# A change to a kernel

A Trainium2 kernel in raw Bass. Each change is traced through the code before it is run; then its result is given, and at the end why.

## The inputs

From the reference program:

~~~python
kernel_name = 'mk_lm_tower_d2_tok_ids1024_r4_ea20c1'
~~~

The reference program's inputs, by name, type and shape:

~~~text
x: int32 [8, 512]
L0_tok_emb: float32 [8000, 256]
L0_tok_pos_emb: float32 [1024, 256]
L0_tok_A_diag: float32 [4, 64]
L0_tok_B: float32 [4, 256, 64]
L0_tok_C: float32 [4, 64, 256]
L0_tok_D: float32 [4, 256, 256]
L0_tok_w1: float32 [4, 256, 1024]
L0_tok_b1: float32 [4, 1024]
L0_tok_w2: float32 [4, 1024, 256]
L0_tok_b2: float32 [4, 256]
L0_tok_ln1_s: float32 [4, 256]
L0_tok_ln1_b: float32 [4, 256]
L0_tok_ln2_s: float32 [4, 256]
L0_tok_ln2_b: float32 [4, 256]
L0_tok_lnf_s: float32 [256]
L0_tok_lnf_b: float32 [256]
L0_attn_W_qkv: float32 [256, 768]
L0_attn_b_qkv: float32 [768]
L0_attn_W_out: float32 [256, 256]
L0_attn_b_out: float32 [256]
L0_ffn_norm_weight: float32 [256]
L0_ffn_gate_weight: bfloat16 [8, 256]
L0_ffn_gate_bias: bfloat16 [8]
L0_ffn_mlp1_weight: bfloat16 [8, 512, 256]
L0_ffn_mlp1_bias: bfloat16 [8, 512]
L0_ffn_mlp2_weight: bfloat16 [8, 256, 256]
L0_ffn_mlp2_bias: bfloat16 [8, 256]
L1_attn_Wq: float32 [256, 256]
L1_attn_Wk: float32 [256, 256]
L1_attn_Wv: float32 [256, 256]
L1_attn_Wo: float32 [256, 256]
L1_attn_bo: float32 [256]
L1_attn_w: float32 [16]
L1_attn_v: float32 [16]
L1_ffn_router_w: float32 [256, 16]
L1_ffn_router_bias: float32 [16]
L1_ffn_expert_gate_w: float32 [15, 256, 128]
L1_ffn_expert_up_w: float32 [15, 256, 128]
L1_ffn_expert_down_w: float32 [15, 128, 256]
L1_ffn_conv_w: float32 [128, 256, 3]
L1_ffn_shared_up_w: float32 [256, 128]
L1_ffn_shared_down_w: float32 [128, 256]
~~~

## The kernel

This version passes the check below. Parts that the changes do not touch are left out, as marked.

~~~python
import itertools
from contextlib import ExitStack
import concourse.bass as bass
from concourse import mybir
ALU = mybir.AluOpType
ACT = mybir.ActivationFunctionType
AX_X = mybir.AxisListType.X
F32 = mybir.dt.float32
BF16 = mybir.dt.bfloat16
I32 = mybir.dt.int32
U32 = mybir.dt.uint32
ds = bass.ds
P = 128
NB = 8
T = 512
TT = T // P
D = 256
DK = D // P
ROW = TT * D
EPS = 1e-5
def later(n):
    return not (isinstance(n, int) and n == 0)
class Shared:
    def __init__(self, nc, ctx):
        self.nc = nc
        self.x = ctx.enter_context(nc.sbuf_tensor("x", [P, NB * ROW], F32))
        self.ident = ctx.enter_context(nc.sbuf_tensor("ident", [P, P], F32))
# ... lines 28 to 40 left out
    def rows(self, b, t, n=1):
        return self.x[:, ds(b * ROW + t * D, n * D)]
# ... lines 43 to 52 left out
class Norm:
    def __init__(self, nc, ctx, stage_sem, name):
        def sem(n):
            return stage_sem(f"{name}_{n}")
        def sb(n, shape):
            return ctx.enter_context(nc.sbuf_tensor(f"{name}_{n}", shape, F32))
        self.stats = sb("stats", [P, TT, 6])
        self.mv = sb("mv", [P, TT, 2])
        self.var_eps = sb("var_eps", [P, TT])
        self.rstd = sb("rstd", [P, TT])
        self.stats_done = sem("stats_done")
        self.passed = sem("passed")
        self.mv_done = sem("mv_done")
        self.var_ready = sem("var_ready")
        self.rstd_ready = sem("rstd_ready")
    def vector_stats(self, dve, rows, n):
        for t in range(TT):
            last = dve.bn_stats(self.stats[:, t, :], rows(t))
        last.then_inc(self.stats_done, 1)
        dve.wait_ge(self.stats_done, n + 1).then_inc(self.passed, 1)
        for t in range(TT):
            last = dve.bn_aggr(self.mv[:, t, :], self.stats[:, t, :])
        last.then_inc(self.mv_done, 1)
        dve.wait_ge(self.mv_done, n + 1)
        dve.tensor_scalar(self.var_eps[:, :], self.mv[:, :, 1], EPS, None, ALU.add).then_inc(self.var_ready, 1)
# ... lines 78 to 80 left out
    def vector_apply(self, dve, out, rows, n):
        dve.wait_ge(self.rstd_ready, n + 1)
        for t in range(TT):
            last = dve.tensor_scalar(out(t), rows(t), self.mv[:, t, 0:1], self.rstd[:, t:t + 1],
                                     ALU.subtract, ALU.mult)
        return last
def transpose_tiles(pe, psum, src, ident):
    for k in range(DK):
        for t in range(TT):
            last = pe.transpose(psum(k)[:, t * P:(t + 1) * P], src(t)[:, k * P:(k + 1) * P], ident[:, :])
    return last
class Embedding:
    def __init__(self, nc, S, A, ctx, sem, psum_ids):
        def sb(name, shape, dt=F32):
            return ctx.enter_context(nc.sbuf_tensor(name, shape, dt))
        NT = NB * TT
        self.S, self.A, self.psum_ids = S, A, psum_ids
# ... lines 98 to 109 left out
        S = self.S
# ... lines 111 to 119 left out
        S = self.S
# ... lines 121 to 128 left out
    def vector_indices(self, dve):
        V, turned = self.A["L0_tok_emb"].shape[0], self.psum_ids[:, 0:NB * TT]
# ... lines 131 to 143 left out
def tower_stage(nc, S, A):
# ... lines 145 to 149 left out
    with ExitStack() as ctx:
        def sb(name, shape, dt=F32):
            return ctx.enter_context(nc.sbuf_tensor(name, shape, dt))
        sem = Semaphores(nc, ctx)
        def bank(name, shape):
            return ctx.enter_context(nc.psum_tensor(name, shape, F32))
# ... lines 156 to 176 left out
        psum_y = bank("psum_y", [P, 2, T])
        psum_o = bank("psum_o", [P, 2, T])
# ... lines 179 to 188 left out
        u_done, y_done = sem("u_done"), sem("y_done")
        state_ready, y_added = sem("state_ready"), sem("y_added")
        h_done = sem("h_done")
        hid_ready = sem("hid_ready")
        o_done = sem("o_done")
# ... lines 194 to 249 left out
        def _(pool):
            def add_b2(j):
                pool.wait_ge(xn2_ready, j + 1)
                pool.wait_ge(b2_loaded, 16 * ((j >> 3) + 1))
                xr = S.rows(j & 7, 0, TT).rearrange("p (t c) -> p t c", t=TT)
                pool.tensor_tensor(xr, xr, b2[:, :].unsqueeze(1).to_broadcast([P, TT, D]), ALU.add).then_inc(b2_added, 1)
            def step(j, more, more2):
                add_b2(j)
                if more2:
                    n1.pool_rstd(pool, S.minus_half, j + 2)
                if more:
                    n2.pool_rstd(pool, S.minus_half, j + 1)
# ... lines 262 to 274 left out
        def _(act):
# ... lines 276 to 278 left out
            def turn(j, parity):
                act.wait_ge(t1_done, j + 1)
                act.wait_ge(ln1_loaded, LOADED * ((j >> 3) + 1))
                for k in range(DK):
                    act.activation(xn1T[:, parity, k, :], psum_t[:, k, :], ACT.Identity,
                                   scale=ln1[:, 0, k:k + 1], bias=ln1[:, 1, k:k + 1]).then_inc(xn1T_ready, 1)
# ... lines 285 to 302 left out
            def step(j, parity, more, more2, w2_of=None, w1_of=None):
                if w2_of is not None:
                    high_w2(w2_of)
                act.wait_ge(b1_loaded, 16 * ((j >> 3) + 1))
                if later(j):
                    act.wait_ge(hid_lo, FM // 2 * j)
                for m in range(FM):
                    act.wait_ge(h_done, FM * j + m + 1)
                    act.activation(hid_s[:, 0, m, :], psum_h[:, m % 2, :], ACT.Gelu, bias=b1[:, m:m + 1])
                    act.activation(hid[:, m, :], psum_h[:, m % 2, :], ACT.Gelu, bias=b1[:, m:m + 1]).then_inc(hid_ready, 1)
                if more2:
                    turn(j + 2, parity)
                if w1_of is not None:
                    high_w1(w1_of)
                if more:
                    turn2(j + 1)
            high_w1(0)
            turn(0, 0)
            turn2(0)
            turn(1, 1)
            layers(act, step)
        @block.vector
        def _(dve):
            def norm1(j):
                rows = lambda t: S.rows(j & 7, t)
                n1.vector_stats(dve, rows, j)
                if later(j):
                    dve.wait_ge(t1_done, j)
                n1.vector_apply(dve, lambda t: xn1[:, t, :], rows, j).then_inc(xn1_ready, 1)
            def scan(j):
                dve.wait_ge(u_done, j + 1)
                dve.wait_ge(b_loaded, LOADED * ((j >> 3) + 1))
                dve.tensor_tensor_scan(state[:, :], decay[:, 0:1].to_broadcast([NS, T]), psum_y[0:NS, 0, :],
                                       0.0, ALU.mult, ALU.add).then_inc(state_ready, 1)
            def add_y(j):
                dve.wait_ge(y_done, j + 1)
                for half in range(2):
                    xr = S.rows(j & 7, 2 * half, 2)
                    last = dve.tensor_tensor(xr, psum_y[:, half, :], xr, ALU.add)
                last.then_inc(y_added, 1)
            def norm2_stats(j):
                dve.wait_ge(y_added, j + 1).then_inc(n2.passed, 1)
                n2.vector_stats(dve, lambda t: S.rows(j & 7, t), j)
            def norm2_apply(j):
                if later(j):
                    dve.wait_ge(t2_done, j)
                n2.vector_apply(dve, lambda t: xn2[:, t, :], lambda t: S.rows(j & 7, t), j).then_inc(xn2_ready, 1)
            def add_o(j, half):
                if half == 0:
                    dve.wait_ge(b2_added, j + 1)
                dve.wait_ge(o_done, 2 * j + half + 1)
                xr = S.rows(j & 7, 2 * half, 2)
                dve.tensor_tensor(xr, psum_o[:, half, :], xr, ALU.add).then_inc(o_added, 1)
                if half:
                    dve.wait_ge(o_added, 2 * j + 4).then_inc(n1.passed, 1)
            def low_w1(l):
                dve.wait_ge(w1_hi, l + 1)
                dve.tensor_tensor(w1_s[:, 1, :, :], w1[:, :, :], w1_s[:, 0, :, :].bitcast(F32), ALU.subtract).then_inc(w1_split, 1)
            def low_w2(l):
                dve.wait_ge(w2_hi, l + 1)
                dve.tensor_tensor(w2_s[:, 1, :, :], w2[:, :, :], w2_s[:, 0, :, :].bitcast(F32), ALU.subtract).then_inc(w2_split, 1)
            def low_xn2T(j):
                dve.wait_ge(xn2T_ready, DK * (j + 1))
                dve.tensor_tensor(xn2T_s[:, 1, :, :], xn2T[:, :, :], xn2T_s[:, 0, :, :].bitcast(F32), ALU.subtract).then_inc(xn2T_lo, 1)
            def low_hid(j, m):
                dve.wait_ge(hid_ready, 2 + FM * j + m + 2)
                dve.tensor_tensor(hid_s[:, 1, m:m + 2, :], hid[:, m:m + 2, :], hid_s[:, 0, m:m + 2, :].bitcast(F32),
                                  ALU.subtract).then_inc(hid_lo, 1)
            def step(j, parity, more, more2, w2_of=None, w1_of=None):
                if w2_of is not None:
                    low_w2(w2_of)
                if more2:
                    norm1(j + 2)
                low_hid(j, 0)
                if more:
                    scan(j + 1)
                low_hid(j, 2)
                low_hid(j, 4)
                if more:
                    add_y(j + 1)
                    norm2_stats(j + 1)
                low_hid(j, 6)
                if more:
                    norm2_apply(j + 1)
                if w1_of is not None:
                    low_w1(w1_of)
                add_o(j, 0)
                if more:
                    low_xn2T(j + 1)
                add_o(j, 1)
            dve.memset(n1.stats[:, :, :], 0.0).then_inc(o_added, 2)
# ... lines 394 to 401 left out
            add_y(0)
# ... lines 403 to 409 left out
            layers(dve, step)
        @block.tensor
        def _(pe):
            def turn1(j):
                pe.wait_ge(xn1_ready, j + 1)
                transpose_tiles(pe, lambda k: psum_t[:, k, :], lambda t: xn1[:, t, :], S.ident).then_inc(t1_done, 1)
            def turn2(j):
                pe.wait_ge(xn2_ready, j + 1)
                transpose_tiles(pe, lambda k: psum_t[:, k, :], lambda t: xn2[:, t, :], S.ident).then_inc(t2_done, 1)
            def ssm_in(j, parity):
                pe.wait_ge(xn1T_ready, DK * (j + 1))
                pe.wait_ge(b_loaded, LOADED * ((j >> 3) + 1))
                for k in range(DK):
                    mm = pe.matmul(psum_y[0:NS, 0, :], wb[:, k, :], xn1T[:, parity, k, :], start=(k == 0), stop=(k == DK - 1))
                mm.then_inc(u_done, 1)
            def ssm_out(j, parity):
                pe.wait_ge(state_ready, j + 1)
                pe.wait_ge(cd_loaded, LOADED * ((j >> 3) + 1))
                for t in range(TT):
                    tok = slice(t * P, (t + 1) * P)
                    out = psum_y[:, t // 2, (t % 2) * D:(t % 2 + 1) * D]
# ... lines 431 to 433 left out
                mm.then_inc(y_done, 1)
# ... lines 435 to 446 left out
            def mlp_out(j, t):
# ... lines 448 to 452 left out
                for n, (h_part, w_part) in enumerate(TERMS):
                    if t == 0 and n == 2:
                        pe.wait_ge(hid_lo, FM // 2 * (j + 1))
                    for m in range(FM):
                        mm = pe.matmul(psum_o[:, t // 2, (t % 2) * D:(t % 2 + 1) * D], hid_s[:, h_part, m, t * P:(t + 1) * P],
                                       w2_s[:, w_part, m, :], start=(n == 0 and m == 0), stop=(n == 2 and m == FM - 1))
                if t % 2:
                    mm.then_inc(o_done, 1)
            def step(j, parity, more, more2, w2_of=None, w1_of=None):
                mlp_in(j, range(FM // 2))
                if more:
                    pe.wait_ge(y_added, j + 1)
                    ssm_in(j + 1, 1 - parity)
                mlp_in(j, range(FM // 2, FM - 2))
                if more:
                    ssm_out(j + 1, 1 - parity)
                mlp_in(j, range(FM - 2, FM))
                if more2:
                    turn1(j + 2)
                mlp_out(j, 0)
                mlp_out(j, 1)
                if more:
                    if more2:
                        pe.wait_ge(xn1T_ready, DK * (j + 3))
                    turn2(j + 1)
                mlp_out(j, 2)
                mlp_out(j, 3)
            embedding.tensor_turn(pe)
            turn1(0)
            ssm_in(0, 0)
            ssm_out(0, 0)
            turn2(0)
            pe.wait_ge(xn2T_ready, DK)
            turn1(1)
            layers(pe, step)
def window_attention_stage(nc, S, A):
    HEADS, HD, WIN = 16, 16, 64
    HOP = WIN // 2
    NW = T // WIN
# ... lines 492 to 498 stand in the diff
        sem = Semaphores(nc, ctx, "wa_")
        def bank(name, shape):
            return ctx.enter_context(nc.psum_tensor(f"wa_{name}", shape, F32))
        wqkv = sb("wqkv", [P, DK, 3 * D])
        wout = sb("wout", [P, DK, D])
        b_qk = sb("b_qk", [P, 2 * D])
# ... lines 505 to 517 stand in the diff
        o_sb = sb("o_sb", [P, 2, 4, NW, HD])
        o_rows = sb("o_rows", [P, TT, D])
        oT = sb("oT", [P, DK, T])
        nf, na = Norm(nc, ctx, sem, "nf"), Norm(nc, ctx, sem, "na")
# ... lines 522 to 534 stand in the diff
        ot_done, oT_ready = sem("ot_done"), sem("oT_ready")
        y_done, b_added = sem("y_done"), sem("b_added")
        y_added = sem("y_added")
        passed = sem("passed")
        block = ctx.enter_context(nc.Block())
        def place(n, half):
# ... lines 541 to 561 stand in the diff
        def _(pool):
            pool.memset(mask[:, :], 0.0).then_inc(mask_step, 1)
            mg = mask[:, :].rearrange("p (g j) -> p g j", j=HD)
            pool.wait_ge(mask_step, 1)
            pool.affine_select(out=mg, in_=mg, compare_op=ALU.is_ge, fill=MASKED, base=0,
                               pattern=[[-HD, P // HD], [0, HD]], channel_multiplier=1).then_inc(mask_step, 1)
            pool.wait_ge(mask_step, 2)
            pool.affine_select(out=mg, in_=mg, compare_op=ALU.is_ge, fill=MASKED, base=HD - 1,
                               pattern=[[HD, P // HD], [0, HD]], channel_multiplier=-1).then_inc(mask_ready, 1)
            def add_row(row, b, wait, value, done):
                pool.wait_ge(wait, value).then_inc(passed, 1)
# ... lines 573 to 579 stand in the diff
                add_row(b_out, b, xn_ready, b + 1, b_added)
        @block.scalar
# ... lines 582 to 656 stand in the diff
                                      psum_o[:, half, :].rearrange("p (n w j) -> p n w j", n=NW, w=4),
                                      inv[:, half, :].unsqueeze(2).unsqueeze(3).to_broadcast([P, NW, 4, HD]),
                                      ALU.mult).then_inc(o_ready, 1)
            def add_y(b):
                dve.wait_ge(b_added, b + 1)
# ... lines 662 to 694 stand in the diff
                        mm = pe.transpose(psum_w[:, k, t * P:(t + 1) * P], xn[:, t, k * P:(k + 1) * P], S.ident[:, :])
                mm.then_inc(t_done, 1)
            def queries(b):
                pe.wait_ge(xnT_ready, 2 * b + 2)
                for i, first in enumerate((0, P, HOP, HOP + P)):
                    if i >= 2:
                        pe.wait_ge(qk_ready, 4 * b + i - 1)
                    for k in range(DK):
                        mm = pe.matmul(psum_w[:, i % 2, :], xnT[:, k, first:first + P], wqkv[:, k, 0:2 * D],
                                       start=(k == 0), stop=(k == DK - 1))
                    mm.then_inc(qk_done, 1)
            def values(b):
                pe.wait_ge(qk_ready, 4 * b + 4)
                for m in range(DK):
                    for k in range(DK):
                        mm = pe.matmul(psum_w[:, m, 0:USED], wqkv[:, k, 2 * D + m * P:2 * D + (m + 1) * P],
                                       xnT[:, k, 0:USED], start=(k == 0), stop=(k == DK - 1))
# ... lines 712 to 729 stand in the diff
                pe.wait_ge(pT_ready, b + 1)
                pe.wait_ge(vT_ready, 2 * b + 2)
                for half in range(2):
# ... lines 733 to 777 stand in the diff
    I = I2 // 2
    IK = I // P
    LIMIT = 7.0
    NE = E * NB
    with ExitStack() as ctx:
        def sb(name, shape, dt=F32):
            return ctx.enter_context(nc.sbuf_tensor(f"be_{name}", shape, dt))
        sem = Semaphores(nc, ctx, "be_")
        def bank(name, shape, dt=F32):
            return ctx.enter_context(nc.psum_tensor(f"be_{name}", shape, dt))
        w1_raw = sb("w1_raw", [P, E * IK * 2, D], BF16)
        w2_raw = sb("w2_raw", [P, E * DK, I], BF16)
        w1T = sb("w1T", [P, DK, E * IK * 2 * P], BF16)
        w2T = sb("w2T", [P, IK, E * D])
        gate_raw = sb("gate_raw", [E, D], BF16)
        gateT = sb("gateT", [P, DK, E], BF16)
        b1_raw, b1_f = sb("b1_raw", [E, I2], BF16), sb("b1_f", [E, I2])
        b1T = sb("b1T", [P, IK, 2, E])
        b2_raw, b2_f = sb("b2_raw", [E, D], BF16), sb("b2_f", [E, D])
        gb_raw, gb = sb("gb_raw", [P, E], BF16), sb("gb", [P, E])
        norm_w = sb("norm_w", [P, D])
        ident16 = sb("ident16", [P, P], BF16)
        lane_i, lane = sb("lane_i", [P, E], I32), sb("lane", [P, E])
        xc = sb("xc", [P, 2 * ROW], BF16)
        square = sb("square", [P, TT, D])
        sumsq = sb("sumsq", [P, TT])
        ms_eps, rms = sb("ms_eps", [P, TT]), sb("rms", [P, TT])
        normed = sb("normed", [P, TT, D], BF16)
        nT = sb("nT", [P, 2 * DK * T], BF16)
        logits16, logits = sb("logits16", [P, TT, E], BF16), sb("logits", [P, TT, E])
# ... lines 808 to 819 left out
        psum_o = bank("psum_o", [P, 2, T])
# ... lines 821 to 831 left out
        o_done, o_read = sem("o_done"), sem("o_read")
        out_step, passed = sem("out_step"), sem("passed")
        block = ctx.enter_context(nc.Block())
        def par(buf, b, n, at=0, size=None):
            return buf[:, ds((b & 1) * n + at, n if size is None else size)]
        @block.sync
        def _(sp):
            for e in range(E):
                for it in range(IK):
                    src = A["L0_ffn_mlp1_weight"][e].rearrange("(t p s) h -> t p s h", s=2, p=P)[it]
                    at = (e * IK + it) * 2
                    sp.dma_start(w1_raw[:, at:at + 2, :], src).then_inc(raw_loaded, 16)
            sp.dma_start(w2_raw[:, :, :], A["L0_ffn_mlp2_weight"].rearrange("e (t p) i -> p (e t) i", p=P)).then_inc(raw_loaded, 16)
            for to, frm in [(gate_raw[:, :], A["L0_ffn_gate_weight"]), (b1_raw[:, :], A["L0_ffn_mlp1_bias"]),
                            (b2_raw[:, :], A["L0_ffn_mlp2_bias"]),
                            (gb_raw[:, :], A["L0_ffn_gate_bias"].rearrange("(o n) -> o n", o=1).to_broadcast([P, E])),
                            (norm_w[:, :], A["L0_ffn_norm_weight"].rearrange("(o n) -> o n", o=1).to_broadcast([P, D]))]:
                sp.dma_start(to, frm).then_inc(raw_loaded, 16)
# ... lines 850 to 852 left out
        def _(pool):
            pool.iota(lane_i[:, :], pattern=[[1, E]], base=0, channel_multiplier=0).then_inc(lane_made, 1)
            def norms(b):
                nm.pool_rstd(pool, S.minus_half, b)
                pool.wait_ge(ms_ready, b + 1)
                pool.tensor_tensor(rms[:, :], ms_eps[:, :], S.minus_half[:, :], ALU.pow).then_inc(rms_ready, 1)
            with pool.Fori(0, NB) as b:
                norms(b)
        @block.scalar
        def _(act):
            def squares(b):
                act.wait_ge(xc_ready, b + 1)
                for t in range(TT):
                    last = act.activation(square[:, t, :], par(xc, b, ROW, t * D, D), ACT.Square, accum_out=sumsq[:, t:t + 1])
                last.then_inc(sumsq_ready, 1)
            def turned(b):
                act.wait_ge(t_done, b + 1)
                act.activation(par(nT, b, DK * T), psum_t[:, :, :].rearrange("p k n -> p (k n)"), ACT.Identity).then_inc(nT_ready, 1)
            def weights(b):
                act.wait_ge(gap_ready, b + 1)
                act.activation(wgt[:, 0, :], gap[:, :], ACT.Sigmoid)
                act.activation(wgt[:, 1, :], gap[:, :], ACT.Sigmoid, scale=-1.0).then_inc(wgt_ready, 1)
            def spread(b):
                act.wait_ge(combT_done, b + 1)
                act.activation(combT[:, :], psum_r[0:E, :], ACT.Identity).then_inc(combT_ready, 1)
# ... lines 878 to 883 left out
            turned(0)
            weights(0)
            spread(0)
            def sequence(b, more):
                with act.Fori(0, E // 2) as e:
                    gates(b, e)
                for e in range(E // 2, E):
                    if more and e == 5:
                        squares(b + 1)
                    if more and e == 6:
                        turned(b + 1)
                    if more and e == 7:
                        weights(b + 1)
                    gates(b, e)
                if more:
                    spread(b + 1)
            with act.Fori(0, NB - 1) as b:
# ... lines 901 to 903 left out
        def _(dve):
            dve.wait_ge(raw_loaded, RAW)
            dve.wait_ge(lane_made, 1)
            for to, frm in [(lane, lane_i), (b1_f, b1_raw), (b2_f, b2_raw), (gb, gb_raw), (ident16, S.ident)]:
                dve.tensor_copy(to[:, :], frm[:, :]).then_inc(cast_done, 1)
# ... lines 909 to 924 left out
            def layer_norm(b):
                rows = lambda t: S.rows(b, t)
                nm.vector_stats(dve, rows, b)
                nm.vector_apply(dve, lambda t: par(xc, b, ROW, t * D, D), rows, b).then_inc(xc_ready, 1)
            def rms_norm(b):
                dve.wait_ge(sumsq_ready, b + 1)
                dve.tensor_scalar(ms_eps[:, :], sumsq[:, :], 1.0 / D, EPS, ALU.mult, ALU.add).then_inc(ms_ready, 1)
                dve.wait_ge(rms_ready, b + 1).then_inc(passed, 1)
                for t in range(TT):
                    last = dve.scalar_tensor_tensor(normed[:, t, :], par(xc, b, ROW, t * D, D), rms[:, t:t + 1],
                                                    norm_w[:, :], ALU.mult, ALU.mult)
                last.then_inc(normed_ready, 1)
            R = 7
            def top_two(b):
                at = [R * b]
                def link(ins):
                    at[0] = at[0] + 1
                    ins.then_inc(route, 1)
                    dve.wait_ge(route, at[0]).then_inc(passed, 1)
                dve.wait_ge(logits_done, b + 1)
                link(dve.tensor_tensor(logits16[:, :, :], psum_r[:, 0:TT * E].rearrange("p (t e) -> p t e", t=TT),
                                       gb[:, :].unsqueeze(1).to_broadcast([P, TT, E]), ALU.add))
                link(dve.tensor_copy(logits[:, :, :], logits16[:, :, :]))
                for t in range(TT):
                    last = dve.max(best[:, t, :], logits[:, t, :])
                link(last)
                for t in range(TT):
                    last = dve.max_index(best_i[:, t, :], best[:, t, :], logits[:, t, :])
                dve.tensor_tensor(gap[:, :], best[:, :, 0], best[:, :, 1], ALU.subtract).then_inc(gap_ready, 1)
                link(last)
                link(dve.tensor_copy(pick[:, :, :], best_i[:, :, 0:2]))
                for c in range(2):
                    last = dve.tensor_tensor(hot[:, c, :, :], lane[:, :].unsqueeze(1).to_broadcast([P, TT, E]),
# ... lines 958 to 960 left out
                for c in range(2):
                    last = dve.tensor_tensor(hot[:, c, :, :], hot[:, c, :, :],
# ... lines 963 to 984 left out
            def gather(b, e):
# ... lines 986 to 988 left out
                for t in range(TT):
                    last = dve.scalar_tensor_tensor(acc[:, t, :], psum_o[:, t // 2, (t % 2) * D:(t % 2 + 1) * D],
# ... lines 991 to 1026 left out
        def _(pe):
# ... lines 1028 to 1045 left out
            for it in range(IK):
                for s in range(2):
                    src = b1_f[:, :].rearrange("e (t p s) -> e t s p", s=2, p=P)[:, it, s, :]
# ... lines 1049 to 1052 left out
            def turn(b):
                pe.wait_ge(normed_ready, b + 1)
                transpose_tiles(pe, lambda k: psum_t[:, k, :], lambda t: normed[:, t, :], ident16).then_inc(t_done, 1)
# ... lines 1056 to 1069 left out
            def bias(b):
# ... lines 1071 to 1119 left out
def relative_attention_stage(nc, S, A):
    H = A["L1_attn_w"].shape[0]
    HD = D // H
    HV = HD + 1
    SCALE = HD ** -0.5
    HEADS = NB * H
    QUAD = 4
    QUADS = H // QUAD
# ... lines 1128 to 1132 left out
    with ExitStack() as ctx:
        def sb(name, shape, dt=F32):
            return ctx.enter_context(nc.sbuf_tensor(f"ra_{name}", shape, dt))
        sem = Semaphores(nc, ctx, "ra_")
        def bank(name, shape):
            return ctx.enter_context(nc.psum_tensor(f"ra_{name}", shape, F32))
# ... lines 1139 to 1143 left out
        xn = sb("xn", [P, TT, D])
# ... lines 1145 to 1153 left out
        oT = sb("oT", [HV, 2, T])
# ... lines 1155 to 1160 left out
        scratch = nc.dram_tensor("ra_scratch", (NB, 2, QUADS, 2, 2, 2, HD, T), F32, kind="Internal").ap()
        psum_s = bank("psum_s", [P, TT, T])
        psum_p = bank("psum_p", [P, 2, T])
        psum_o = bank("psum_o", [P, T])
        psum_w = bank("psum_w", [P, T])
# ... lines 1166 to 1168 left out
        xn_ready, bo_added, ctx_copied = sem("xn_ready"), sem("bo_added"), sem("ctx_copied")
        w_done, w_free = sem("w_done"), sem("w_free")
        hi_ready, stored, st_loaded = sem("hi_ready"), sem("stored"), [sem("st_loaded0"), sem("st_loaded1")]
        s_done, z_ready = sem("s_done"), sem("z_ready")
        nm_ready, em_ready, exp_done = sem("nm_ready"), sem("em_ready"), sem("exp_done")
# ... lines 1174 to 1176 left out
        o_done, oT_ready, back_done = sem("o_done"), sem("oT_ready"), sem("back_done")
        inv_ready, ctx_done = sem("inv_ready"), sem("ctx_done")
        passed, vones = sem("passed"), sem("vones")
# ... lines 1180 to 1201 left out
        def _(sp):
# ... lines 1203 to 1213 left out
            def load(b, q, parity):
                if later(b) or q:
                    sp.wait_ge(s_done, TT * (b * H + q * QUAD + 2 * parity - 2))
                for s in range(2):
                    at = 64 * s
                    for st, qk, parts in ((q_st, 0, ((0, 2, 0), (2, 1, 0))), (k_st, 1, ((0, 1, 0), (1, 2, 0)))):
                        for row, n, part in parts:
                            dst = st[at + HD * row:at + HD * (row + n), parity, :]
                            src = scratch[ds(b, 1), qk, q, parity, s, part:part + n, :, :].rearrange("o c r n -> (o c r) n")
# ... lines 1223 to 1277 left out
        def _(act):
# ... lines 1279 to 1281 left out
            for h in range(H):
                act.activation(rhat[:, h * T:(h + 1) * T], dist[:, :], ACT.Sigmoid, scale=w_all[:, h:h + 1],
                               bias=minus_v[:, h:h + 1]).then_inc(r_sigmoid, 1)
# ... lines 1285 to 1298 left out
            def tick(b, i):
# ... lines 1300 to 1317 left out
                if has(h, 0):
                    act.wait_ge(nm_ready, h + 1)
                    act.activation(em[:, i % 2, :], nm[:, i % 2, :], ACT.Exp).then_inc(em_ready, 1)
                    for t in range(TT):
                        n = (t + 1) * P
                        act.activation(p[:, i % 2, t, 0:n], z[:, i % 2, t, 0:n], ACT.Exp, scale=SCALE,
                                       bias=nm[:, i % 2, t:t + 1]).then_inc(exp_done, 1)
# ... lines 1325 to 1346 left out
            def rows_of(b):
                return lambda t: S.rows(b, t)
# ... lines 1349 to 1506 left out
def experts_stage(nc, S, A, out):
    E = A["L1_ffn_router_w"].shape[1]
    EX, _, I = A["L1_ffn_expert_gate_w"].shape
    KS = A["L1_ffn_conv_w"].shape[2]
    PAD = KS - 1
    TP = PAD + T
    NT = NB * TT
    ROWLEN = S.ROWLEN
    BLOCKS, RESULTS = S.ex_blocks, S.ex_results
# ... lines 1516 to 1519 left out
    with ExitStack() as ctx:
        def sb(name, shape, dt=F32):
            return ctx.enter_context(nc.sbuf_tensor(f"ex_{name}", shape, dt))
        sem = Semaphores(nc, ctx, "ex_")
# ... lines 1524 to 1528 left out
        rows = sb("rows", [P, NT, ROWLEN])
        zT = sb("zT", [P, DK, NB * TP])
        stats, mv = sb("stats", [P, NT, 6]), sb("mv", [P, NT, 2])
        var_eps, rstd = sb("var_eps", [P, NT]), sb("rstd", [P, NT])
        gate, hid = sb("gate", [I, 2, T]), sb("hid", [I, 2, T])
        iota_i, descend = sb("iota_i", [P, E], I32), sb("descend", [P, E])
        step_i, step = sb("step_i", [P, NT], I32), sb("step", [P, NT])
# ... lines 1536 to 1544 left out
        gap, second, total, den = sb("gap", [P, NT]), sb("second", [P, NT]), sb("total", [P, NT]), sb("den", [P, NT])
# ... lines 1546 to 1551 left out
        after = zT[:, :, :].rearrange("p k n -> p (k n)")
# ... lines 1553 to 1558 left out
        bank = [ctx.enter_context(nc.psum_tensor(f"ex_bank{n}", [P, T], F32)) for n in range(8)]
        loaded, w_loaded = sem("loaded"), sem("w_loaded")
        prep_turned, prep_copied, zeroed = sem("prep_turned"), sem("prep_copied"), sem("zeroed")
        consts_made, consts_cast = sem("consts_made"), sem("consts_cast")
        norm_step, var_ready, rstd_ready, z_ready = sem("norm_step"), sem("var_ready"), sem("rstd_ready"), sem("z_ready")
# ... lines 1564 to 1567 left out
        gu_done, silu_done, hid_ready, o_done, x_added = sem("gu_done"), sem("silu_done"), sem("hid_ready"), sem("o_done"), sem("x_added")
        zs_loaded = [sem(f"zs_loaded{n}") for n in range(RING)]
        zs_turned, zsT_ready, bgu_done, bsilu_done = sem("zs_turned"), sem("zsT_ready"), sem("bgu_done"), sem("bsilu_done")
        h_ready, h_turned, hT_ready, y_done, y_ready = sem("h_ready"), sem("h_turned"), sem("hT_ready"), sem("y_done"), sem("y_ready")
# ... lines 1572 to 1734 left out
            def highest(c, of):
                link(dve.tensor_reduce(best[:, c, :], of, AX_X, ALU.max))
                link(dve.tensor_tensor(equal[:, :, :], of, over_experts(best[:, c, :]), ALU.is_equal))
                link(dve.tensor_tensor(pick[:, :, :], equal[:, :, :], over_tiles(descend[:, :]), ALU.mult))
                link(dve.tensor_reduce(first[:, c, :], pick[:, :, :], AX_X, ALU.max))
                link(dve.tensor_tensor(hot[:, c, :, :], over_tiles(descend[:, :]), over_experts(first[:, c, :]), ALU.is_equal))
# ... lines 1741 to 1833 left out
            def turn(b):
                pe.wait_ge(z_ready, b + 1)
                if b >= 2:
                    pe.wait_ge(zT_ready, DK * (b - 1))
                for k in range(DK):
                    for t in range(TT):
                        mm = pe.transpose(bank[(b % 2) * 2 + k][:, t * P:(t + 1) * P], rows[:, b * TT + t, k * P:(k + 1) * P], S.ident[:, :])
                mm.then_inc(t_done, 1)
# ... lines 1842 to 1929 left out
        S = Shared(nc, ctx)
# ... lines 1931 to 1951 left out
~~~

## The check

Each version is built for the chip and then run in the instruction-level simulator with its race detector on. The run must end, and the outputs must be finite and agree with the reference within bounds. A version can fail by a data race, a semaphore race, a deadlock, NaN or inf, wrong values, a read of memory that it has not written, or a refusal by the build. The simulator fills memory that was never written with NaN and refuses most reads of bytes that still belong to an earlier tile.

## Change 1, to the kernel above

~~~diff
--- before.py
+++ after.py
@@ -492,7 +492,7 @@
     USED = (NW - 1) * HOP + WIN
     UT = -(-USED // P)
     SCALE = HD ** -0.5
-    MASKED = -3.0e38
+    MASKED = -1.0e30
     with ExitStack() as ctx:
         def sb(name, shape, dt=F32):
             return ctx.enter_context(nc.sbuf_tensor(f"wa_{name}", shape, dt))
@@ -505,13 +505,13 @@
         b_v = sb("b_v", [P, DK])
         b_out = sb("b_out", [P, D])
         lnf_s, lnf_b = sb("lnf_s", [P, D]), sb("lnf_b", [P, D])
-        mask = sb("mask", [P, P])
-        xn = sb("xn", [P, TT, D])
+        mask, ident16 = sb("mask", [P, P], BF16), sb("ident16", [P, P], BF16)
+        xn = sb("xn", [P, UT, D])
         xnT = sb("xnT", [P, DK, UT * P])
         qk = sb("qk", [P, 4, 2 * D])
-        vT = sb("vT", [P, DK, USED])
+        vT = sb("vT", [P, 2, DK, USED])
         sm = sb("sm", [P, 2 * NW, P])
-        top = sb("top", [P, 2 * NW])
+        top, fall = sb("top", [P, 2 * NW]), sb("fall", [P, 2 * NW])
         total = sb("total", [P, 2 * NW])
         inv = sb("inv", [P, 2, NW])
         pT = sb("pT", [P, 2 * NW, P])
@@ -522,13 +522,15 @@
         scratch = nc.dram_tensor("wa_scratch", (NB, HEADS * HD, 4 * NW * HD), F32, kind="Internal").ap()
         psum_s = bank("psum_s", [P, 4, 4, P])
         psum_w = bank("psum_w", [P, 2, T])
-        psum_o = bank("psum_o", [P, 2, T])
-        w_loaded, v_loaded, mask_ready, mask_step = sem("w_loaded"), sem("v_loaded"), sem("mask_ready"), sem("mask_step")
+        psum_y = bank("psum_y", [P, 2, T])
+        psum_o = psum_s[:, 2:4, :, :].rearrange("p a b c -> p a (b c)")
+        w_loaded, v_loaded = sem("w_loaded"), sem("v_loaded")
+        mask_step, mask_ready, ident16_ready = sem("mask_step"), sem("mask_ready"), sem("ident16_ready")
         lnf_unit, lnf_mul, lnf_done = sem("lnf_unit"), sem("lnf_mul"), sem("lnf_done")
         xn_ready, t_done, xnT_ready = sem("xn_ready"), sem("t_done"), sem("xnT_ready")
         qk_done, qk_ready = sem("qk_done"), sem("qk_ready")
         v_done, vT_ready = sem("v_done"), sem("vT_ready")
-        s_done, sm_step, exp_done = sem("s_done"), sem("sm_step"), sem("exp_done")
+        s_done, top_ready, fall_ready, exp_done = sem("s_done"), sem("top_ready"), sem("fall_ready"), sem("exp_done")
         pT_done, pT_ready = sem("pT_done"), sem("pT_ready")
         inv_ready, o_done, o_ready = sem("inv_ready"), sem("o_done"), sem("o_ready")
         o_stored, o_loaded = sem("o_stored"), sem("o_loaded")
@@ -541,21 +543,22 @@
             return 2 * half + (n // 2) % 2, 2 * (n // 4) + n % 2
         @block.sync
         def _(sp):
+            for to, frm in [(lnf_s, A["L0_tok_lnf_s"]), (lnf_b, A["L0_tok_lnf_b"]),
+                            (b_qk, A["L0_attn_b_qkv"][0:2 * D]), (b_out, A["L0_attn_b_out"])]:
+                sp.dma_start(to[:, :], frm.rearrange("(o n) -> o n", o=1).to_broadcast([P, frm.shape[0]])).then_inc(v_loaded, 16)
             for to, frm in [(wqkv[:, :, :], A["L0_attn_W_qkv"].rearrange("(k p) n -> p k n", p=P)),
                             (wout[:, :, :], A["L0_attn_W_out"].rearrange("(k p) n -> p k n", p=P)),
                             (b_v[:, :], A["L0_attn_b_qkv"][2 * D:3 * D].rearrange("(k p) -> p k", p=P))]:
                 sp.dma_start(to, frm).then_inc(w_loaded, 16)
-            for to, frm in [(b_qk, A["L0_attn_b_qkv"][0:2 * D]), (b_out, A["L0_attn_b_out"]),
-                            (lnf_s, A["L0_tok_lnf_s"]), (lnf_b, A["L0_tok_lnf_b"])]:
-                sp.dma_start(to[:, :], frm.rearrange("(o n) -> o n", o=1).to_broadcast([P, frm.shape[0]])).then_inc(v_loaded, 16)
-            with sp.Fori(0, NB) as b:
+            for b in range(NB):
                 sp.wait_ge(o_ready, 2 * b + 2)
-                sp.dma_start(scratch[ds(b, 1), :, :].rearrange("o (f p) n -> p (o f) n", p=P),
+                sp.dma_start(scratch[b].rearrange("(f p) n -> p f n", p=P),
                              o_sb[:, :, :, :, :].rearrange("p f w n j -> p f (w n j)")).then_inc(o_stored, 16)
                 sp.wait_ge(o_stored, 16 * (b + 1))
-                sp.wait_ge(ot_done, b + 1)
+                if b:
+                    sp.wait_ge(ot_done, b)
                 for n in range(NW):
-                    src = scratch[ds(b, 1), :, :].rearrange("o (h d) (w n j) -> n (o d w) h j", h=HEADS, w=4, n=NW)
+                    src = scratch[b].rearrange("(h d) (w n j) -> n (d w) h j", h=HEADS, w=4, n=NW)
                     sp.dma_start(o_rows[WIN * (n % 2):WIN * (n % 2) + WIN, n // 2, :].rearrange("p (h j) -> p h j", h=HEADS),
                                  src[n]).then_inc(o_loaded, 16)
         @block.gpsimd
@@ -573,7 +576,7 @@
                 xr = S.rows(b, 0, TT).rearrange("p (t c) -> p t c", t=TT)
                 pool.tensor_tensor(xr, xr, row[:, :].unsqueeze(1).to_broadcast([P, TT, D]), ALU.add).then_inc(done, 1)
             pool.wait_ge(v_loaded, 64)
-            with pool.Fori(0, NB) as b:
+            for b in range(NB):
                 nf.pool_rstd(pool, S.minus_half, b)
                 add_row(lnf_b, b, lnf_mul, b + 1, lnf_done)
                 na.pool_rstd(pool, S.minus_half, b)
@@ -582,75 +585,95 @@
         def _(act):
             def turn(b):
                 act.wait_ge(t_done, b + 1)
+                if b:
+                    act.wait_ge(v_done, b)
                 for k in range(DK):
                     act.activation(xnT[:, k, :], psum_w[:, k, 0:UT * P], ACT.Identity).then_inc(xnT_ready, 1)
             def values(b):
                 act.wait_ge(v_done, b + 1)
+                if b >= 2:
+                    act.wait_ge(o_done, b - 1)
                 for m in range(DK):
-                    act.activation(vT[:, m, :], psum_w[:, m, 0:USED], ACT.Identity, bias=b_v[:, m:m + 1]).then_inc(vT_ready, 1)
+                    act.activation(vT[:, b % 2, m, :], psum_w[:, m, 0:USED], ACT.Identity, bias=b_v[:, m:m + 1]).then_inc(vT_ready, 1)
             def probs(b):
-                act.wait_ge(sm_step, 3 * b + 3)
-                act.activation(sm[:, :, :], sm[:, :, :], ACT.Exp, scale=1.0).then_inc(exp_done, 1)
+                for half in range(2):
+                    act.wait_ge(fall_ready, 2 * b + half + 1)
+                    if half == 0 and b:
+                        act.wait_ge(pT_done, b)
+                        act.wait_ge(inv_ready, 2 * b)
+                    for i in range(half * NW, (half + 1) * NW):
+                        last = act.activation(sm[:, i, :], psum_s[:, i // 4, i % 4, :], ACT.Exp, scale=SCALE, bias=fall[:, i:i + 1],
+                                              accum_out=total[:, i:i + 1])
+                    last.then_inc(exp_done, 1)
+            def turned(b):
                 act.wait_ge(pT_done, b + 1)
+                if b:
+                    act.wait_ge(o_done, b)
                 act.activation(pT[:, :, :], psum_s[:, :, :, :].rearrange("p a b c -> p (a b) c"), ACT.Identity).then_inc(pT_ready, 1)
             def rows(b):
-                act.wait_ge(ot_done, b + 2)
+                act.wait_ge(ot_done, b + 1)
+                if b:
+                    act.wait_ge(y_done, b)
                 for k in range(DK):
-                    act.activation(oT[:, k, :], psum_o[:, k, :], ACT.Identity).then_inc(oT_ready, 1)
+                    act.activation(oT[:, k, :], psum_y[:, k, :], ACT.Identity).then_inc(oT_ready, 1)
             act.wait_ge(w_loaded, 48)
             turn(0)
             values(0)
-            def step(b, more, before):
-                if more:
+            for b in range(NB):
+                if b + 1 < NB:
                     turn(b + 1)
                 probs(b)
-                if more:
+                turned(b)
+                if b:
+                    rows(b - 1)
+                if b + 1 < NB:
                     values(b + 1)
-                if before:
-                    rows(b - 1)
-            step(0, True, False)
-            with act.Fori(1, NB - 1) as b:
-                step(b, True, True)
-            step(NB - 1, False, True)
             rows(NB - 1)
         @block.vector
         def _(dve):
-            def norms(b):
-                rows = lambda t: S.rows(b, t)
-                nf.vector_stats(dve, rows, b)
-                nf.vector_apply(dve, rows, rows, b).then_inc(lnf_unit, 1)
+            def rows_of(b):
+                return lambda t: S.rows(b, t)
+            def final_stats(b):
+                nf.vector_stats(dve, rows_of(b), b)
+            def final_apply(b):
+                nf.vector_apply(dve, rows_of(b), rows_of(b), b).then_inc(lnf_unit, 1)
                 dve.wait_ge(lnf_unit, b + 1)
                 xr = S.rows(b, 0, TT).rearrange("p (t c) -> p t c", t=TT)
                 dve.tensor_tensor(xr, xr, lnf_s[:, :].unsqueeze(1).to_broadcast([P, TT, D]), ALU.mult).then_inc(lnf_mul, 1)
-                dve.wait_ge(lnf_done, b + 1).then_inc(na.passed, 1)
-                na.vector_stats(dve, rows, b)
-                if later(b):
+            def unit_stats(b):
+                dve.wait_ge(lnf_done, b + 1)
+                na.vector_stats(dve, rows_of(b), b)
+            def unit_apply(b):
+                if b:
                     dve.wait_ge(t_done, b)
-                na.vector_apply(dve, lambda t: xn[:, t, :], rows, b).then_inc(xn_ready, 1)
-            def add_qk(b):
-                for i in range(4):
-                    dve.wait_ge(qk_done, 4 * b + i + 1)
-                    dve.tensor_tensor(qk[:, i, :], psum_w[:, i % 2, :], b_qk[:, :], ALU.add).then_inc(qk_ready, 1)
-            def softmax(b):
-                dve.wait_ge(s_done, b + 1)
-                dve.scalar_tensor_tensor(sm[:, :, :], psum_s[:, :, :, :].rearrange("p a b c -> p (a b) c"), SCALE,
-                                         mask[:, :].unsqueeze(1).to_broadcast([P, 2 * NW, P]), ALU.mult, ALU.add).then_inc(sm_step, 1)
-                dve.wait_ge(sm_step, 3 * b + 1)
-                dve.tensor_reduce(top[:, :], sm[:, :, :], AX_X, ALU.max).then_inc(sm_step, 1)
-                dve.wait_ge(sm_step, 3 * b + 2)
-                dve.tensor_tensor(sm[:, :, :], sm[:, :, :], top[:, :].unsqueeze(2).to_broadcast([P, 2 * NW, P]),
-                                  ALU.subtract).then_inc(sm_step, 1)
+                dve.wait_ge(na.rstd_ready, b + 1)
+                for t in range(UT):
+                    last = dve.tensor_scalar(xn[:, t, :], S.rows(b, t), na.mv[:, t, 0:1], na.rstd[:, t:t + 1], ALU.subtract, ALU.mult)
+                last.then_inc(xn_ready, 1)
+            def add_qk(b, i):
+                dve.wait_ge(qk_done, 4 * b + i + 1)
+                if b and i == 0:
+                    dve.wait_ge(s_done, 2 * b)
+                dve.tensor_tensor(qk[:, i, :], psum_w[:, i % 2, :], b_qk[:, :], ALU.add).then_inc(qk_ready, 1)
+            def highest(b):
+                for half in range(2):
+                    part = slice(half * NW, (half + 1) * NW)
+                    dve.wait_ge(s_done, 2 * b + half + 1)
+                    if b:
+                        dve.wait_ge(exp_done, 2 * b)
+                    dve.tensor_reduce(top[:, part], psum_s[:, 2 * half:2 * half + 2, :, :].rearrange("p a b c -> p (a b) c"),
+                                      AX_X, ALU.max).then_inc(top_ready, 1)
+                    dve.wait_ge(top_ready, 2 * b + half + 1)
+                    dve.tensor_scalar(fall[:, part], top[:, part], -SCALE, None, ALU.mult).then_inc(fall_ready, 1)
             def sums(b):
-                dve.wait_ge(exp_done, b + 1)
-                dve.tensor_reduce(total[:, :], sm[:, :, :], AX_X, ALU.add).then_inc(inv_ready, 1)
-                dve.wait_ge(inv_ready, 3 * b + 1)
+                dve.wait_ge(exp_done, 2 * b + 2)
                 for half in range(2):
                     dve.reciprocal(inv[:, half, :].rearrange("p (a c e) -> p c a e", a=2, c=2),
                                    total[:, half * NW:(half + 1) * NW].rearrange("p (c a e) -> p c a e", c=2, a=2)).then_inc(inv_ready, 1)
             def outputs(b):
                 dve.wait_ge(o_done, b + 1)
-                dve.wait_ge(inv_ready, 3 * b + 3)
-                if later(b):
+                dve.wait_ge(inv_ready, 2 * b + 2)
+                if b:
                     dve.wait_ge(o_stored, 16 * b)
                 for half in range(2):
                     dve.tensor_tensor(o_sb[:, half, :, :, :].rearrange("p w n j -> p n w j"),
@@ -662,33 +685,45 @@
                 dve.wait_ge(y_done, b + 1)
                 for half in range(2):
                     xr = S.rows(b, 2 * half, 2)
-                    dve.tensor_tensor(xr, psum_w[:, half, :], xr, ALU.add).then_inc(y_added, 1)
+                    dve.tensor_tensor(xr, psum_y[:, half, :], xr, ALU.add).then_inc(y_added, 1)
+            dve.tensor_copy(ident16[:, :], S.ident[:, :]).then_inc(ident16_ready, 1)
+            final_stats(0)
             dve.wait_ge(v_loaded, 64)
-            dve.wait_ge(mask_ready, 1)
-            dve.memset(na.stats[:, :, :], 0.0).then_inc(y_added, 1)
-            norms(0)
-            add_qk(0)
-            def step(b, more, before):
-                softmax(b)
-                if more:
-                    norms(b + 1)
+            final_apply(0)
+            final_stats(1)
+            unit_stats(0)
+            final_apply(1)
+            unit_apply(0)
+            for i in range(4):
+                add_qk(0, i)
+            unit_stats(1)
+            unit_apply(1)
+            for b in range(NB):
+                ahead = b + 2 < NB
+                if ahead:
+                    final_stats(b + 2)
+                highest(b)
+                if b + 1 < NB:
+                    add_qk(b + 1, 0)
+                if ahead:
+                    final_apply(b + 2)
+                if b + 1 < NB:
+                    for i in range(1, 4):
+                        add_qk(b + 1, i)
+                if ahead:
+                    unit_stats(b + 2)
+                    unit_apply(b + 2)
                 sums(b)
-                if more:
-                    add_qk(b + 1)
+                if b:
+                    add_y(b - 1)
                 outputs(b)
-                if before:
-                    add_y(b - 1)
-            step(0, True, False)
-            with dve.Fori(1, NB - 1) as b:
-                step(b, True, True)
-            step(NB - 1, False, True)
             add_y(NB - 1)
         @block.tensor
         def _(pe):
             pe.wait_ge(w_loaded, 48)
             def turn(b):
                 pe.wait_ge(xn_ready, b + 1)
-                if later(b):
+                if b:
                     pe.wait_ge(vT_ready, 2 * b)
                 for k in range(DK):
                     for t in range(UT):
@@ -712,18 +747,28 @@
                 mm.then_inc(v_done, 1)
             def scores(b):
                 pe.wait_ge(qk_ready, 4 * b + 4)
+                if b == 0:
+                    pe.wait_ge(mask_ready, 1)
+                    pe.wait_ge(ident16_ready, 1)
+                else:
+                    pe.wait_ge(pT_ready, b)
                 for half in range(2):
+                    if half and b:
+                        pe.wait_ge(o_ready, 2 * b)
+                    for bank_ in (2 * half, 2 * half + 1):
+                        pe.matmul(psum_s[:, bank_, :, :], ident16[:, :], mask[:, :].unsqueeze(1).to_broadcast([P, 4, P]), start=True, stop=False)
                     for n in range(NW):
                         bank_, spot = place(n, half)
                         off = (n // 2) % 2 * WIN
                         tile = 2 * (n % 2) + n // 4
                         q = qk[off:off + WIN, tile, half * P:(half + 1) * P]
                         k = qk[off:off + WIN, tile, D + half * P:D + (half + 1) * P]
-                        mm = pe.matmul(psum_s[:, bank_, spot, :], q, k, start=True, stop=True)
-                mm.then_inc(s_done, 1)
+                        mm = pe.matmul(psum_s[:, bank_, spot, :], q, k, start=False, stop=True)
+                    mm.then_inc(s_done, 1)
             def attend(b):
-                pe.wait_ge(exp_done, b + 1)
                 for i in range(2 * NW):
+                    if i % NW == 0:
+                        pe.wait_ge(exp_done, 2 * b + i // NW + 1)
                     mm = pe.transpose(psum_s[:, i // 4, i % 4, :], sm[:, i, :], S.ident[:, :])
                 mm.then_inc(pT_done, 1)
             def outputs(b):
@@ -733,45 +778,38 @@
                     for n in range(NW):
                         bank_, spot = place(n, half)
                         mm = pe.matmul(psum_o[:, half, n * WIN:(n + 1) * WIN], pT[:, 4 * bank_ + spot, :],
-                                       vT[:, half, n * HOP:n * HOP + WIN], start=True, stop=True)
+                                       vT[:, b % 2, half, n * HOP:n * HOP + WIN], start=True, stop=True)
                 mm.then_inc(o_done, 1)
             def turn_rows(b):
                 pe.wait_ge(o_loaded, 16 * NW * (b + 1))
-                transpose_tiles(pe, lambda k: psum_o[:, k, :], lambda t: o_rows[:, t, :], S.ident).then_inc(ot_done, 1)
+                if b:
+                    pe.wait_ge(y_added, 2 * b)
+                transpose_tiles(pe, lambda k: psum_y[:, k, :], lambda t: o_rows[:, t, :], S.ident).then_inc(ot_done, 1)
             def project(b):
                 pe.wait_ge(oT_ready, 2 * b + 2)
                 for t in range(TT):
                     for k in range(DK):
-                        mm = pe.matmul(psum_w[:, t // 2, (t % 2) * D:(t % 2 + 1) * D], oT[:, k, t * P:(t + 1) * P],
+                        mm = pe.matmul(psum_y[:, t // 2, (t % 2) * D:(t % 2 + 1) * D], oT[:, k, t * P:(t + 1) * P],
                                        wout[:, k, :], start=(k == 0), stop=(k == DK - 1))
                 mm.then_inc(y_done, 1)
-            pe.transpose(psum_o[:, 0, 0:P], S.ident[:, :], S.ident[:, :]).then_inc(ot_done, 1)
             turn(0)
             queries(0)
             values(0)
-            def step(b, more, before):
+            for b in range(NB):
+                if b + 1 < NB:
+                    turn(b + 1)
                 scores(b)
-                if more:
-                    if before:
-                        pe.wait_ge(y_added, 2 * b - 1)
-                    turn(b + 1)
+                if b + 1 < NB:
                     queries(b + 1)
                 attend(b)
+                if b:
+                    turn_rows(b - 1)
+                if b + 1 < NB:
+                    values(b + 1)
+                if b:
+                    project(b - 1)
                 outputs(b)
-                if more:
-                    values(b + 1)
-                if before:
-                    pe.wait_ge(o_ready, 2 * b + 2)
-                    turn_rows(b - 1)
-                    if more:
-                        pe.wait_ge(vT_ready, 2 * b + 4)
-                    project(b - 1)
-            step(0, True, False)
-            with pe.Fori(1, NB - 1) as b:
-                step(b, True, True)
-            step(NB - 1, False, True)
             turn_rows(NB - 1)
-            pe.wait_ge(y_added, 2 * NB - 1)
             project(NB - 1)
 def bf16_experts_stage(nc, S, A):
     E, I2, _ = A["L0_ffn_mlp1_weight"].shape
~~~

### Trace

1. The diff, hunk by hunk.
 - Constants: `MASKED` goes from -3.0e38 to -1.0e30.
 - Buffers: `mask` becomes BF16 and `ident16` (BF16) is new. `xn` goes from TT to UT tiles, `vT` gains a parity dimension, and `fall` is new.
 - PSUM and semaphores: `psum_y` (2 banks) is new, and `psum_o` becomes a view of `psum_s` banks 2 and 3. `sm_step` gives way to `top_ready` and `fall_ready`, and `ident16_ready` is added.
 - Sync: the loads are reordered, the loop is unrolled, and `ot_done` is waited at b instead of b + 1.
 - Pool: `Fori` becomes a Python loop; the body keeps its order.
 - Scalar: exp reads `psum_s` with `accum_out=total`; `turned` is split off; `rows` reads `psum_y`.
 - Vector: `norms` is split into `final_stats`, `final_apply`, `unit_stats` and `unit_apply`, in a new pipelined order. `highest` replaces `softmax`, and the `na.stats` memset goes.
 - PE `scores`: a mask matmul opens each bank and score matmuls accumulate onto it. Other PE hunks: new waits, `psum_y`, and a new step order.

2. PSUM space and aliasing. `psum_s` is 4·4·128 = 2048 fp32 per partition, which is 4 banks; `psum_w` and `psum_y` take 2 each, so 8 of 8. Can the `psum_o` alias be overwritten early? `outputs(b)` waits `pT_ready, b + 1`, after Scalar has read all of `psum_s`. `scores(b + 1)` half 0 waits `pT_ready` at b + 1 and touches banks 0 and 1. Its half 1 waits `o_ready` at 2(b + 1), after Vector has read both halves of `psum_o`. The alias closes.

3. Mask accumulation. `start=True, stop=False` with `ident16` and the broadcast mask covers all 512 columns of the bank; four `start=False` matmuls then add one 128-column spot each. By the Trainium skill's PSUM page, `first_mm` clears the bank's bits and writes, and later matmuls without it add where bits are set. That is the intended sum. Row tiles: `place` gives bank `2 * half + (n // 2) % 2` and `off` is `(n // 2) % 2 * WIN`, so rows 0–63 feed one bank and rows 64–127 the other, and two row tiles never share a bank. Both mask operands are BF16 in SBUF. Numerically, -1e30 times 0.25 plus `fall` goes to exp 0, and the maximum is found among unmasked entries.

4. Writers of the new names. `ident16` is written by `dve.tensor_copy(...).then_inc(ident16_ready, 1)`, the first Vector instruction, and PE waits for it with `mask_ready` before b = 0's mask matmul. `fall` is written under `fall_ready`, which Scalar waits at 2b + half + 1. `total` comes from `accum_out` and is read after `exp_done, 2 * b + 2`.

5. Reuse of `sm`, `top`, `total`. `probs(b)` waits `pT_done, b` before overwriting `sm` and `inv_ready, 2 * b` before overwriting `total`. `highest(b)` waits `exp_done, 2 * b` before overwriting `top` and, through it, `fall`. The `inv_ready` count is now 2 per b, and `outputs` asks for 2b + 2. These agree.

6. `y_added`. The memset that added 1 is gone, so the count is 2(b + 1) after `add_y(b)`. `turn_rows(b)` waits `y_added, 2 * b`, which means `add_y(b - 1)` is done. The counts agree.

7. The Vector prologue against the Pool loop. Vector issues, in order: `final_stats(0)`, `final_apply(0)`, `final_stats(1)`, `unit_stats(0)`, `final_apply(1)`, `unit_apply(0)`, four `add_qk(0, i)`, `unit_stats(1)`, `unit_apply(1)`. Pool issues per b:
 - `nf.pool_rstd(pool, S.minus_half, b)`
 - `add_row(lnf_b, b, lnf_mul, b + 1, lnf_done)`
 - `na.pool_rstd(pool, S.minus_half, b)`
 - `add_row(b_out, b, xn_ready, b + 1, b_added)`

 The last is a line kept from the passing code, inside the loop by its indent. `add_row` begins with `pool.wait_ge(wait, value).then_inc(passed, 1)`, so Pool stops there until `xn_ready` reaches b + 1.

8. First trip by hand.
 - Vector `final_stats(0)`: `nf.var_ready` = 1. Pool `nf.pool_rstd(0)` supplies `nf.rstd_ready` = 1.
 - Vector `final_apply(0)`: `wait_ge(self.rstd_ready, 1)` passes; `lnf_unit` = 1, then `lnf_mul` = 1.
 - Pool `add_row(lnf_b, 0)`: `lnf_mul` ≥ 1 passes; `lnf_done` = 1.
 - Vector `final_stats(1)`: `nf.var_ready` = 2; it waits only on its own `stats_done` and `mv_done`.
 - Vector `unit_stats(0)`: `lnf_done` ≥ 1 passes; `na.var_ready` = 1. Pool `na.pool_rstd(0)` runs.
 - Pool next reaches `add_row(b_out, 0)` and waits `xn_ready` ≥ 1.
 - Vector next reaches `final_apply(1)`: `vector_apply` issues `dve.wait_ge(self.rstd_ready, n + 1)`, i.e. `nf.rstd_ready` ≥ 2.

9. Can either wait be met? The printed increment of `xn_ready` is `last.then_inc(xn_ready, 1)` in `unit_apply`; `unit_apply(0)` stands after `final_apply(1)` on Vector's in-order stream. The second `nf.rstd_ready` needs `nf.pool_rstd(1)`, at the head of Pool's b = 1 trip, behind the `xn_ready` wait. Vector waits for Pool and Pool for Vector, so there is a cycle.

10. Could the left-out body of `pool_rstd` break the cycle? It is not printed, but its consumer counts one per n (`n + 1`), and `nf.pool_rstd(1)` needs `var_eps` of sequence 1, passed in a separate call. No printed line runs that call before `add_row(b_out, 0)`. The before version did not meet this: `norms(b)` finished `na.vector_apply(...).then_inc(xn_ready, 1)` before the next `nf.vector_apply`, so Pool's order and Vector's order agreed.

11. Steady state, for comparison. In the loop, `final_apply(b + 2)` needs Pool past `add_row(b_out, b + 1)`, i.e. `xn_ready` ≥ b + 2, given by `unit_apply(b + 1)` one trip earlier. With b = 0 that is `unit_apply(1)`, at the end of the prologue. So only the prologue's swap of `final_apply(1)` ahead of `unit_apply(0)` closes the cycle. The last trips (b = 6, 7) skip `ahead` and add nothing.

12. The other engines at that moment. PE waits in `turn(0)` at `xn_ready, 1`; Scalar waits `t_done, 1`; sync, after its loads, waits `o_ready, 2`. None can raise `xn_ready` or `nf.rstd_ready`. Work before the stall is only norm work, the mask, the copy of `ident16` and loads. `final_apply(0)` reads `lnf_s` after `v_loaded` ≥ 64, so no race is visible there.

13. Weighing. The PSUM alias and new count arithmetic close. The crossed wait in step 9 holds on every schedule, because both streams are in program order and each wait precedes the increment the other needs. It is met in the first sequence of the window attention stage, before any new matmul runs. The forecast is a hang: Vector at `nf.rstd_ready` ≥ 2, Pool at `xn_ready` ≥ 1.

Verdict before the run: it deadlocks (chance of passing: 4 in 100).

### Result

The version deadlocked.

~~~text
DeadlockException: Deadlock detected!
simulate(): machine quiescent with 56 timeline(s) still parked — deadlock:
  core 0 I-7134: parked on SemWait { wait: SyncWait { sync_type: semaphore, id: 144, ant_name: Some("wa_o_ready"), wait_mode: sem_ge_imm, wait_value: Some(2), wait_reg: None }, receive_overhead_ns: 0 }
  core 0 I-7246: parked on SemWait { wait: SyncWait { sync_type: semaphore, id: 129, ant_name: Some("wa_xn_ready"), wait_mode: sem_ge_imm, wait_value: Some(1), wait_reg: None }, receive_overhead_ns: 8 }
  core 0 I-7308: parked on SemWait { wait: SyncWait { sync_type: semaphore, id: 130, ant_name: Some("wa_t_done"), wait_mode: sem_ge_imm, wait_value: Some(1), wait_reg: None }, receive_overhead_ns: 8 }
  core 0 I-7626: parked on SemWait { wait: SyncWait { sync_type: semaphore, id: 115, ant_name: Some("wa_nf_rstd_ready"), wait_mode: sem_ge_imm, wait_value: Some(2), wait_reg: None }, receive_overhead_ns: 7 }
[cut]
~~~

## Why change 1 failed

Another version passed the same check. Against the failing version:

~~~diff
--- before.py
+++ after.py
@@ -690,10 +690,10 @@
             final_stats(0)
             dve.wait_ge(v_loaded, 64)
             final_apply(0)
+            unit_stats(0)
             final_stats(1)
-            unit_stats(0)
+            unit_apply(0)
             final_apply(1)
-            unit_apply(0)
             for i in range(4):
                 add_qk(0, i)
             unit_stats(1)
@@ -763,7 +763,7 @@
                         tile = 2 * (n % 2) + n // 4
                         q = qk[off:off + WIN, tile, half * P:(half + 1) * P]
                         k = qk[off:off + WIN, tile, D + half * P:D + (half + 1) * P]
-                        mm = pe.matmul(psum_s[:, bank_, spot, :], q, k, start=False, stop=True)
+                        mm = pe.matmul(psum_s[:, bank_, spot, :], q, k, start=False, stop=(n in (5, 7)))
                     mm.then_inc(s_done, 1)
             def attend(b):
                 for i in range(2 * NW):
~~~

The message shows one wait at `wa_nf_rstd_ready` ≥ 2 and one at `wa_xn_ready` ≥ 1. The first is Vector in `final_apply(1)`, whose `vector_apply` issues `dve.wait_ge(self.rstd_ready, n + 1)`. The second, I-7246, is numbered between sync's I-7134 and Scalar's I-7308, and the Pool block stands between those two in the code, so it is Pool's; the list is cut before any PE line.

Vector's prologue puts `final_apply(1)` ahead of `unit_apply(0)`, which issues the first `last.then_inc(xn_ready, 1)`. Pool, after its first `na.pool_rstd`, stops in `add_row(b_out, b, xn_ready, b + 1, b_added)` at b = 0. `nf.pool_rstd` for b = 1, which supplies the second `rstd_ready`, stands behind that wait. Each engine's wait precedes the increment the other needs. `wa_t_done` ≥ 1 and `wa_o_ready` ≥ 2 are consequences.

In the earlier kernel `norms(b)` ended with `xn_ready` before the next `nf.vector_apply`, so both orders agreed.

The repair issues `unit_apply(0)` before `final_apply(1)`; that swap cures the cycle. Moving `unit_stats(0)` ahead of `final_stats(1)` is not needed for it, since `final_stats(1)` waits on nothing from Pool. The `stop` edit does not touch these waits.

The deciding rule comes from the code: two in-order streams with crossed waits. A chip would hang too (not run), since the Trainium skill's architecture page gives each engine its own instruction stream, synchronized only through semaphores.

The trace in hindsight. The forecast was right. Steps 7 to 9 decided it: the prologue order, Pool's order, and the crossed waits with `nf.rstd_ready` ≥ 2 and `xn_ready` ≥ 1, as the message prints. Step 12's waits of Scalar and sync match the message; PE's own wait at `xn_ready` ≥ 1 is not among the printed lines, which are cut. Step 10 rested on the left-out body of `pool_rstd`, inferring one count per call; the result bears that out. Step 3's mask accumulation stays untested by this run, which stopped before any such matmul. The passing version also changes its `stop=True` to `stop=(n in (5, 7))`, the last score matmul of each bank; whether the simulator objects to the old form was not run, while the PSUM page gives `last_mm` no effect on hardware.

To carry over. When a change software-pipelines one engine's prologue, write the other engine's loop order beside it and check that every awaited increment stands ahead of any wait that depends on it, prologue included, because a correct steady state does not cover the prologue.
